# A change to a kernel

A Trainium2 kernel in raw Bass. Each change is traced through the code before it is run; then its result is given, and at the end why.

## The inputs

From the reference program:

~~~python
kernel_name = 'mk_seq_postln_d1_jaxref_r8_b9e803'
~~~

The reference program's inputs, by name, type and shape:

~~~text
L0_attn_input_embeds: bfloat16 [4, 1024, 128]
L0_attn_Wq: bfloat16 [1024, 128]
L0_attn_bq: bfloat16 [1024]
L0_attn_Wk: bfloat16 [1024, 128]
L0_attn_bk: bfloat16 [1024]
L0_attn_Wv: bfloat16 [1024, 128]
L0_attn_bv: bfloat16 [1024]
L0_attn_Wo: bfloat16 [128, 1024]
L0_attn_bo: bfloat16 [128]
L0_ffn_w12: float32 [8, 256, 128]
L0_ffn_w3: float32 [8, 128, 128]
L0_ffn_shared_w1: float32 [512, 128]
L0_ffn_shared_w2: float32 [512, 128]
L0_ffn_shared_w3: float32 [128, 512]
L0_ffn_router_w: float32 [8, 128]
L0_ffn_expert_bias: float32 [8]
~~~

## The kernel

This version passes the check below. Parts that the changes do not touch are left out, as marked.

~~~python
from contextlib import ExitStack
import numpy as np
import concourse.bass as bass
from concourse import mybir
F32 = mybir.dt.float32
F32R = mybir.dt.float32r
BF16 = mybir.dt.bfloat16
ALU = mybir.AluOpType
ACT = mybir.ActivationFunctionType
AX = mybir.AxisListType
P = 128
NB, S, D = 4, 1024, 128
NH, DH = 16, 64
PAIRS = NH // 2
NT = NB * S // P
KT = S // P
NE, FH = 8, 128
NSH = 4
NBLK = NE + NSH
GT = 4
NG = NT // GT
EPS = 1e-5
SCALE = DH ** -0.5
BODIES = NB * PAIRS // 2
LEAD = 12
PBUF = 8
HALF = 512
PRO_EVACS = 11
CHAIN = NE + 3
BODY_EVACS = 16
EVAC_AT = 0
PV_AT = {5: (0, 1), 6: (2, 3), 7: (4, 5)}
PV_LATE = {0: (6,), 1: (7,)}
ODD = ({0: ("q", 0), 2: ("q", 1), 4: ("k", 0), 6: ("k", 1), 10: ("m", 0)}, {2: ("v", 0), 4: ("v", 1), 10: ("m", 0)})
V_SLOT = 1
SC = 1
ORDER = ((1, 0, 2), (1, 0, 2))
def odd_products(t, last):
    kept = {kind: True for kind in "qkvm"}
    if last:
        kept["q"] = kept["k"] = False
        if t >= V_SLOT + 2 - 0 or t == 2:
            kept["v"] = False
        if t == 3:
            kept["v"] = kept["m"] = False
    return {s: x for s, x in ODD[t % 2].items() if kept[x[0]]}
def is_static(x):
    return isinstance(x, int)
def build(nc, a, out):
    ctx = ExitStack()
    with ctx:
        def sb(name, shape, dt):
            return ctx.enter_context(nc.sbuf_tensor(name, shape, dt))
        def sem(name):
            return ctx.enter_context(nc.semaphore(name))
        ARENA = NT * NH * DH
# ... lines 57 to 63 left out
        x1 = xT[:].rearrange("p (t d) -> p t d", t=NT)
        xtok = sb("xtok", [P, NT, D], BF16)
        wqkv = sb("wqkv", [P, 3, NH * DH], BF16)
        wq, wk, wv = (wqkv[:, k, :] for k in range(3))
        bq = sb("bq", [P, PAIRS], BF16)
        bk = sb("bk", [P, PAIRS], BF16)
        bqf = sb("bqf", [P, PAIRS], F32)
        bkf = sb("bkf", [P, PAIRS], F32)
        bv = sb("bv", [1, NH * DH], BF16)
        bo = sb("bo", [1, D], BF16)
        wo = sb("wo", [P, PAIRS, D], BF16)
        w3 = wqkv[:].rearrange("p a n -> p (a n)").bitcast(F32).rearrange("p (b d) -> p b d", b=NBLK)
        w_hi = sb("w_hi", [P, 2 * NBLK, FH], F32R)
        w_lo = sb("w_lo", [P, 2 * NBLK, FH], F32R)
        rw = sb("rw", [P, 3, NE], BF16)
        rw_rest = sb("rw_rest", [P, 2, NE], F32)
        ebias = sb("ebias", [P, NE], F32)
        earlier = sb("earlier", [P, NE, NE], F32)
        cos = sb("cos", [P, S], BF16)
        sin = sb("sin", [P, S], BF16)
        ident = sb("ident", [P, P], BF16)
        ones = sb("ones", [1, P], BF16)
        eps = sb("eps", [P, GT], F32)
        power = sb("power", [P, GT], F32)
        qk_aug = sb("qk_aug", [P, 2, 2, 2, S], BF16)
        q_aug, k_aug = qk_aug[:, :, :, 0, :], qk_aug[:, :, :, 1, :]
        qk_raw = sb("qk_raw", [P, 2, S], BF16)
        qk_swap = sb("qk_swap", [P, 2, S], BF16)
        qk_cos = sb("qk_cos", [P, 2, S], BF16)
        qk_rope = sb("qk_rope", [P, 2, S], BF16)
# ... lines 94 to 99 left out
        recip = sb("recip", [P, 2, KT], F32)
        aug_f = qk_aug[:].rearrange("p a b k s -> p (a b k s)").bitcast(F32)
        raw_w = sb("raw_w", [P, 2 * NBLK, FH], F32)
        sum1 = sb("sum1", [P, GT, D], F32)
        attn_tr = qk_raw
        stat = sb("stat", [P, GT, 6], F32)
        spacer = sb("spacer", [P, 1], F32)
        mv = sb("mv", [P, GT, 2], F32)
        var = sb("var", [P, GT], F32)
        rstd = sb("rstd", [P, GT], F32)
        shift = sb("shift", [P, GT], F32)
        x1T = sb("x1T", [P, NB * S], F32R)
        x1Tb = qk_cos[:].rearrange("p a s -> p (a s)")
        sig, sel, rank, gate = (
            qk_rope[:].rearrange("p a s -> p (a s)").bitcast(F32)[:, NT * NE * k:NT * NE * (k + 1)]
            .rearrange("p (t e) -> p t e", t=NT) for k in range(4))
        above = aug_f[:, 0:NT * NE * NE].rearrange("p (t e f) -> p t e f", t=NT, e=NE)
        equal = aug_f[:, NT * NE * NE:2 * NT * NE * NE].rearrange("p (t e f) -> p t e f", t=NT, e=NE)
        silu = prob[:].rearrange("p a s -> p (a s)").bitcast(F32)[:, 0:1024].rearrange("p (a s) -> p a s", a=2)
        acc = sb("acc", [P, 2, D], F32)
        pS = ctx.enter_context(nc.psum_tensor("pS", [P, 2, 512], F32))
        pY = ctx.enter_context(nc.psum_tensor("pY", [P, 2, 512], F32))
        ring = ctx.enter_context(nc.psum_tensor("ring", [P, 2, 1024], F32))
        odd = pY[:, 1, :]
        o_view = pY[:, 0, 0:4 * (DH + 1)].rearrange("p (q c) -> p q c", q=4)
        odd_m = pY[0:2 * KT, 1, 0:P // 2].bitcast(BF16)
        ld_qk = sem("ld_qk")
        ld_v = sem("ld_v")
        ld_rope = sem("ld_rope")
        ld_w = sem("ld_w")
        ld_b = sem("ld_b")
        ld_w3 = sem("ld_w3")
        ld_id = sem("ld_id")
        aug_zero = sem("aug_zero")
        memz = [sem("zeros_even"), sem("zeros_odd")]
        consts = sem("consts")
        bias_f = sem("bias_f")
        score_full = sem("score_full")
# ... lines 138 to 145 left out
        scaled = sem("scaled")
# ... lines 147 to 156 left out
        w_split = sem("w_split")
        r_split = sem("r_split")
        tr_full = sem("tr_full")
        tr_done = sem("tr_done")
        y_full = sem("y_full")
        sum1_done = sem("sum1_done")
# ... lines 163 to 173 left out
        rt = sem("rt")
# ... lines 175 to 182 left out
        BLOCKS = [(0, 64), (32, 96)]
        MROW = [32, 0]
        ZROW = 34
        @block.sync
        def _(sp):
# ... lines 188 to 191 left out
            sp.dma_start(wk, a["wkT"]).then_inc(ld_qk, 16)
            sp.dma_start(cos[:], a["cos"]).then_inc(ld_rope, 16)
            sp.dma_start(sin[:], a["sin"]).then_inc(ld_rope, 16)
            sp.dma_start(wv, a["wvT"]).then_inc(ld_v, 16)
            sp.dma_start(bv[:], a["bv"]).then_inc(ld_v, 16)
            sp.dma_start(ident[:], a["ident"]).then_inc(ld_id, 16)
            def swap():
                for r in range(2):
                    sp.dma_start(qk_swap[64 * r:64 * r + 64, :, :],
                                 qk_raw[64 - 64 * r:128 - 64 * r, :, :]).then_inc(swap_in, 16)
            def spread(par, old=True):
                for h in range(2):
                    for b in BLOCKS[h]:
                        sp.dma_start(qk_aug[b:b + 32, par, h, :, :],
                                     qk_rope[b:b + 32, :, :]).then_inc(aug_in, 16)
                if old:
                    for h in range(2):
                        sp.dma_start(q_aug[MROW[h]:MROW[h] + 2, par, h, :],
                                     k_aug[ZROW:ZROW + 2, par, 0, :]).then_inc(aug_in, 16)
            def maxima(par, h):
                sp.dma_start(q_aug[MROW[h]:MROW[h] + 2, par, h, :], nmax_t[:]).then_inc(mrow_in, 16)
# ... lines 213 to 215 left out
            sp.wait_ge(rope0, 8)
            spread(0, old=False)
            sp.dma_start(xT[:, S:], a["xT"][:, S:]).then_inc(ld_qk, 16)
            sp.wait_ge(bias_done, 2)
            swap()
            sp.wait_ge(misc_done, PRO_EVACS)
            maxima(0, 0)
            sp.dma_start(xtok[:], a["xtok"]).then_inc(ld_b, 16)
            sp.dma_start(bo[:], a["bo"]).then_inc(ld_b, 16)
            sp.dma_start(wo[:], a["woT"]).then_inc(ld_b, 16)
            sp.dma_start(raw_w[:], a["w_upT"]).then_inc(ld_w, 16)
            sp.dma_start(raw_rw[:], a["rwT"]).then_inc(ld_b, 16)
            sp.dma_start(ebias[:], a["ebias"]).then_inc(ld_b, 16)
            sp.dma_start(earlier[:], a["earlier"]).then_inc(ld_b, 16)
            def body(j, last=False):
                evacs = j * BODY_EVACS + PRO_EVACS
                for t in range(4):
                    g = j * 4 + t
                    n = j * 2 + t // 2
                    order = sorted(odd_products(t, last).items())
                    if t % 2 == 0 and not (last and t == 2):
                        if not (is_static(j) and j == 0 and t == 0):
                            sp.wait_ge(st_full, g * 16)
                        sp.wait_ge(rope_done, n * 2 + 2)
                        spread((t // 2 + 1) % 2)
                    for i, (_, (kind, _)) in enumerate(order):
                        if kind == "m":
                            sp.wait_ge(misc_done, evacs + i + 1)
                            maxima(((t + 1) % 4) // 2, (t + 1) % 2)
                    evacs = evacs + len(order)
                    if t % 2 == 0 and not last:
                        sp.wait_ge(bias_done, n * 2 + 4)
                        swap()
# ... lines 249 to 260 left out
        def _(pe):
            def score_mm(r, par, h, q, half):
                mm = pe.matmul(ring[:, r, half * 512:half * 512 + 512], q_aug[:, par, h, q * P:q * P + P],
                               k_aug[:, par, h, half * 512:half * 512 + 512], start=True, stop=True)
                if half:
                    mm.then_inc(score_full, 1)
            def qk_mm(kind, half, n_b, n_p):
                w = wq if kind == "q" else wk
                pe.matmul(odd, w[:, bass.ts(n_p, P)], xT[:, bass.ds(n_b * S + half * 512, 512)],
                          start=True, stop=True).then_inc(misc_full, 1)
            def v_mm(half, n_b, n_p):
                for k in range(4):
                    o = pY[:, 1, k * P:k * P + P]
                    pe.matmul(o, xT[:, bass.ds(n_b * S + half * 512 + k * P, P)], wv[:, bass.ts(n_p, P)],
                              start=True, stop=False, skip_group_check=True)
                    mm = pe.matmul(o, ones[:], bv[:, bass.ts(n_p, P)], start=False, stop=True,
                                   skip_group_check=True)
                mm.then_inc(misc_full, 1)
            def max_tr(head_par):
                pe.transpose(odd_m, nmax_hl[:, head_par, :], ident[:]).then_inc(misc_full, 1)
            def pv_mm(par, h, qh, kt):
                for q in range(4):
                    mm = pe.matmul(o_view[:, q, :], prob[:, kt, q * P:q * P + P], vt[:, par, kt, h, :],
                                   start=(kt == 0 and q == 0), stop=(kt == KT - 1), skip_group_check=True)
                mm.then_inc(pv_done, 1)
            pe.wait_ge(ld_qk, 80)
            qk_mm("q", 0, 0, 0)
# ... lines 288 to 309 left out
            pe.wait_ge(ld_qk, 96)
            def body(j, last=False):
                evacs = j * BODY_EVACS + PRO_EVACS
                for t in range(4):
                    g = j * 4 + t
                    par, h = t // 2, t % 2
                    extra = odd_products(t, last)
                    for s in range(16):
                        qh, kt = s // 8, s % 8
                        e = g * 16 + s
                        begin = is_static(j) and j == 0 and t == 0
                        if s == 0:
                            pe.wait_ge(mrow_in, g * 16 + 16)
                        if not (begin and s < 2):
                            pe.wait_ge(exp_done, e - 1)
                        pe.matmul(pS[:, s % 2, :], k_aug[:, par, h, kt * P:kt * P + P],
                                  q_aug[:, par, h, qh * HALF:qh * HALF + HALF],
                                  start=True, stop=True).then_inc(st_full, 1)
                        def scores():
                            m = 8 * t + s // 2 + LEAD
                            if s % 2 == SC and not (last and m >= 32):
                                t1 = (m // 8) % 4
                                if t1 % 2 == 0 and m % 8 == 0:
                                    pe.wait_ge(aug_in, (j * 2 + t // 2) * 96 + 160)
                                pe.wait_ge(max_done, j * 32 + m - 1)
                                for half in range(2):
                                    score_mm(m % 2, t1 // 2, t1 % 2, m % 8, half)
                        def products():
                            if not (begin and qh == 0):
                                tp = (t - 1) % 4 if qh == 0 else t
                                for k in PV_LATE.get(kt, ()):
                                    pv_mm(tp // 2, tp % 2, 1 - qh, k)
                            for k in PV_AT.get(kt, ()):
                                if k == 0 and not (begin and qh == 0):
                                    pe.wait_ge(out_copied, g * 2 + qh)
                                pv_mm(par, h, qh, k)
                        def odd_product():
                            nonlocal evacs
                            if s in extra:
                                kind, half = extra[s]
                                if kind == "m":
                                    pe.wait_ge(hl_done, g + 2)
                                pe.wait_ge(misc_done, evacs)
                                evacs = evacs + 1
                                if kind == "m":
                                    max_tr((t + 1) % 2)
                                elif kind == "v":
                                    if t < 2:
                                        v_mm(half, j // 4, j % 4 * 2 + 1)
                                    else:
                                        v_mm(half, (j + 1) // 4, (j + 1) % 4 * 2)
                                else:
                                    qk_mm(kind, half, (j + 1) // 4, (j + 1) % 4 * 2 + t // 2)
                        for step in ORDER[s % 2]:
                            (scores, products, odd_product)[step]()
                if last:
                    for i, late in sorted(PV_LATE.items()):
                        pe.wait_ge(exp_done, g * 16 + 15 + i)
                        for k in late:
                            pv_mm(1, 1, 1, k)
            body(0)
            with pe.Fori(1, BODIES - 1) as j:
                body(j)
            body(BODIES - 1, True)
            pe.wait_ge(scaled, NB * NH)
            pe.wait_ge(ld_b, 96)
            def b1_tr(T, r):
                for c in range(PAIRS):
                    mm = pe.matmul(ring[:, r, c * P:c * P + P], attn_t[:, T, c * P:c * P + P], ident[:],
                                   start=True, stop=True, skip_group_check=True)
                mm.then_inc(tr_full, 1)
            def b1_proj(T, r):
                for c in range(PAIRS):
                    pe.matmul(pY[:, r, 0:D], attn_tr[:, r, c * P:c * P + P], wo[:, c, :],
                              start=(c == 0), stop=False)
                pe.matmul(pY[:, r, 0:D], ones[:], bo[:], start=False, stop=True).then_inc(y_full, 1)
            pe.wait_ge(max_done, NB * NH * KT)
            pe.wait_ge(misc_done, (BODIES - 1) * BODY_EVACS + PRO_EVACS + 5)
            b1_tr(0, 0)
            def x1_tr():
                for u in range(GT):
                    mm = pe.matmul(pS[:, 0, u * P:u * P + P], x1[:, x1_at[0] * GT + u, :], ident[:],
                                   start=True, stop=True, skip_group_check=True)
                mm.then_inc(x1t_full, 1)
            x1_at = [0]
            def router(G):
                pe.wait_ge(x1t_b, G + 1)
                for u in range(GT):
                    for part in range(3):
                        mm = pe.matmul(pS[:, 1, bass.ds((G * GT + u) * NE, NE)],
                                       x1Tb[:, u * P:u * P + P], rw[:, part, :],
                                       start=(part == 0), stop=(part == 2), skip_group_check=True)
                mm.then_inc(logit_full, 1)
            def b1_group(G, last=False):
                begin = is_static(G) and G == 0
                for u in range(GT):
                    T = G * GT + u
                    if not (last and u == GT - 1):
                        if not (begin and u == 0):
                            pe.wait_ge(tr_done, T)
                        b1_tr(T + 1, (u + 1) % 2)
                    if u == 0 and not (is_static(G) and G < 2):
                        router(G - 2)
                    if u == 2 and not begin:
                        pe.wait_ge(x1_done, G)
                        x1_at[0] = G - 1
                        x1_tr()
                    pe.wait_ge(tr_done, T + 1)
                    if not (begin and u < 2):
                        pe.wait_ge(sum1_done, T - 1)
                    b1_proj(T, u % 2)
            pe.wait_ge(r_split, 5)
            b1_group(0)
            b1_group(1)
            with pe.Fori(2, NG - 1) as G:
                b1_group(G)
            b1_group(NG - 1, True)
            router(NG - 2)
            pe.wait_ge(x1_done, NG)
            x1_at[0] = NG - 1
            x1_tr()
            router(NG - 1)
            pe.wait_ge(w_split, 2)
            pe.wait_ge(ld_w3, 16)
            pe.wait_ge(x1t_r, NG)
            pe.wait_ge(x1t_b, NG)
            pe.wait_ge(eneg_done, 1)
            pe.wait_ge(sum1_done, NT)
            Y = [pY[:, 0, :], pY[:, 1, :], ring[:, 1, 512:1024]]
            H = [(pS[:, 0, :], pS[:, 1, :]), (ring[:, 0, 0:512], ring[:, 0, 512:1024])]
            def ffn_up(G, c, first):
                i = G * NBLK + c
                for k in range(2):
                    if not (first and c < 2):
                        pe.wait_ge((silu_done, hid_done)[k], i - 1)
                    b = 2 * c + k
                    for part in range(2):
                        mm = pe.matmul(H[c % 2][k], (w_hi, w_lo)[part][:, b, :], x1T[:, bass.ts(G, 512)],
                                       start=(part == 0), stop=(part == 1))
                mm.then_inc(h_full, 1)
            def ffn_down(G, c, gp, first):
                u, part = c // 3, c % 3
                if not (first and u == 0):
                    pe.wait_ge(ac, (G * GT + u - 1) * CHAIN + (4, 8, 9)[part])
                for b in range(4):
                    blk = part * 4 + b
                    o = Y[part][:, b * D:b * D + D] if part < 2 else Y[2][:, 0:D]
                    mm = pe.matmul(o, hid[:, gp, blk, u * P:u * P + P], w3[:, blk, :],
                                   start=(part < 2 or b == 0), stop=(part < 2 or b == 3),
                                   skip_group_check=True)
                mm.then_inc(yp_full, 1)
            def ffn_group(G, gp, first=False, second=False):
                for c in range(NBLK):
                    ffn_up(G, c, first)
                    if not first:
                        if c == 0:
                            pe.wait_ge(hid_done, G * NBLK)
                        ffn_down(G - 1, c, 1 - gp, second)
            ffn_group(0, 0, True)
            ffn_group(1, 1, False, True)
            with pe.Fori(1, NG // 2) as i:
                ffn_group(i * 2, 0)
                ffn_group(i * 2 + 1, 1)
            pe.wait_ge(hid_done, NG * NBLK)
            for c in range(NBLK):
                ffn_down(NG - 1, c, 1, False)
        @block.vector
        def _(dve):
            def aug_ones(h):
                dve.memset(k_aug[MROW[h]:MROW[h] + 2, :, h, :], 1.0).then_inc(aug_zero, 1)
# ... lines 480 to 492 left out
            for k in range(2):
                dve.wait_ge(misc_done, 2 * k + 2)
                dve.tensor_scalar(qk_raw[:, k, :], qk_raw[:, k, :], (bqf, bkf)[k][:, 0:1], None,
                                  ALU.add).then_inc(rope0, 1)
            for k in range(2):
                dve.wait_ge(rope0, k + 1)
                dve.tensor_tensor(qk_cos[:, k, :], qk_raw[:, k, :], cos[:], ALU.mult).then_inc(rope0, 1)
            aug_ones(1)
            dve.wait_ge(swap_in, 32)
            for k in range(2):
                dve.tensor_tensor(qk_swap[:, k, :], qk_swap[:, k, :], sin[:], ALU.mult).then_inc(rope0, 1)
            for k in range(2):
                dve.wait_ge(rope0, 5 + k)
                dve.tensor_tensor(qk_rope[:, k, :], qk_cos[:, k, :], qk_swap[:, k, :], ALU.add).then_inc(rope0, 1)
            def row_max(r, hp, q, count):
                dve.wait_ge(score_full, count)
                dve.tensor_reduce(nmax[:, hp, q:q + 1], ring[:, r, :], AX.X, ALU.max,
                                  negate=True).then_inc(max_done, 1)
            def split_max(hp, head):
                dve.wait_ge(max_done, head * 8 + 8)
                dve.tensor_copy(nmax_hl[:, hp, 0:KT], nmax[:, hp, :]).then_inc(hi_done, 1)
                dve.wait_ge(hi_done, head + 1)
                dve.tensor_tensor(nmax_hl[:, hp, KT:2 * KT], nmax[:, hp, :], nmax_hl[:, hp, 0:KT],
                                  ALU.subtract).then_inc(hl_done, 1)
            def copy_out(g, hp, half, first):
                dve.wait_ge(pv_done, g * 16 + half * 8 + 8)
                if half == 0 and not first:
                    dve.wait_ge(scaled, g - 1)
                dve.tensor_copy(o_sum[:, hp, 4 * half:4 * half + 4, :], o_view).then_inc(out_copied, 1)
            def reciprocals(g, hp):
                dve.wait_ge(out_copied, g * 2 + 2)
                dve.reciprocal(recip[:, hp, :], o_sum[:, hp, :, DH]).then_inc(rec_done, 1)
            for m in range(LEAD):
                if m == KT:
                    split_max(0, 0)
                row_max(m % 2, m // 8, m % 8, m + 1)
            def body(j, last=False):
                for t in range(4):
                    g = j * 4 + t
                    begin = is_static(j) and j == 0 and t == 0
                    for u in range(KT):
                        m = 8 * t + u + LEAD
                        if not (last and m >= 32):
                            row_max(m % 2, (m // 8) % 2, m % 8, j * 32 + m + 1)
                        if u == 0 and not begin:
                            copy_out(g - 1, (t + 1) % 2, 1, False)
                        if u == 1 and not begin:
                            reciprocals(g - 1, (t + 1) % 2)
                        if u == 3 and not (last and t == 3):
                            split_max((t + 1) % 2, g + 1)
                        if u == 4:
                            copy_out(g, t % 2, 0, is_static(j) and g < 2)
                if last:
                    copy_out(g, 1, 1, False)
                    reciprocals(g, 1)
            body(0)
            with dve.Fori(1, BODIES - 1) as j:
                body(j)
            body(BODIES - 1, True)
            dve.wait_ge(ld_b, 96)
            dve.tensor_copy(rw[:, 0, :], raw_rw[:]).then_inc(r_split, 1)
            dve.wait_ge(r_split, 1)
            dve.tensor_tensor(rw_rest[:, 0, :], raw_rw[:], rw[:, 0, :], ALU.subtract).then_inc(r_split, 1)
            dve.wait_ge(r_split, 2)
            dve.tensor_copy(rw[:, 1, :], rw_rest[:, 0, :]).then_inc(r_split, 1)
            dve.wait_ge(r_split, 3)
            dve.tensor_tensor(rw_rest[:, 1, :], rw_rest[:, 0, :], rw[:, 1, :], ALU.subtract).then_inc(r_split, 1)
            dve.wait_ge(r_split, 4)
            dve.tensor_copy(rw[:, 2, :], rw_rest[:, 1, :]).then_inc(r_split, 1)
            dve.wait_ge(w_split, 2)
            def x1tb_evac(G):
                dve.wait_ge(x1t_r, G + 1)
                if not (is_static(G) and G == 0):
                    dve.wait_ge(logit_full, G)
                dve.tensor_copy(x1Tb[:, 0:512], pS[:, 0, :]).then_inc(x1t_b, 1)
            def moments(count):
                dve.wait_ge(stat_done, count * GT)
                dve.memset(spacer[:], 0.0)
                for u in range(GT):
                    ins = dve.bn_aggr(mv[:, u, :], stat[:, u, :])
                ins.then_inc(mv_done, 1)
            def shifts(count):
                dve.wait_ge(rstd_done, count)
                dve.scalar_tensor_tensor(shift[:], mv[:, :, 0], -1.0, rstd[:], ALU.mult,
                                         ALU.mult).then_inc(shift_done, 1)
                dve.wait_ge(shift_done, count)
            def b1_stat(G, u):
                dve.wait_ge(sum1_done, G * GT + u + 1)
                dve.bn_stats(stat[:, u, :], sum1[:, u, :]).then_inc(stat_done, 1)
            def b1_group(G):
                if not (is_static(G) and G == 0):
                    dve.wait_ge(x1_done, G)
                for u in range(GT):
                    dve.wait_ge(y_full, G * GT + u + 1)
                    dve.tensor_tensor(sum1[:, u, :], pY[:, u % 2, 0:D], xtok[:, G * GT + u, :],
                                      ALU.add).then_inc(sum1_done, 1)
                    if u:
                        b1_stat(G, u - 1)
                b1_stat(G, GT - 1)
                moments(G + 1)
                if not (is_static(G) and G == 0):
                    x1tb_evac(G - 1)
                shifts(G + 1)
                for u in range(GT):
                    ins = dve.tensor_scalar(x1[:, G * GT + u, :], sum1[:, u, :], rstd[:, u:u + 1],
                                            shift[:, u:u + 1], ALU.mult, ALU.add)
                ins.then_inc(x1_done, 1)
            b1_group(0)
# ... lines 601 to 603 left out
            Y = [pY[:, 0, :], pY[:, 1, :], ring[:, 1, 512:1024]]
            H2 = [pS[:, 1, :], ring[:, 0, 512:1024]]
            def up(G, c, gp):
                i = G * NBLK + c
                dve.wait_ge(h_full, i + 1)
                dve.wait_ge(silu_done, i + 1)
                dve.tensor_tensor(hid[:, gp, c, :], silu[:, c % 2, :], H2[c % 2], ALU.mult).then_inc(hid_done, 1)
            def down(G, c, gp, first):
                u, part = c // 3, c % 3
                T = G * GT + u
                n = T * CHAIN
                dve.wait_ge(yp_full, T * 3 + part + 1)
                if part < 2:
                    for b in range(4):
                        e = part * 4 + b
                        y, weight = Y[part][:, b * D:b * D + D], gate[:, T, e:e + 1]
                        if e > 1:
                            dve.wait_ge(ac, n + e - 1)
                        if e == 1:
                            ins = dve.tensor_scalar(acc[:, 1, :], y, weight, None, ALU.mult)
                        else:
                            ins = dve.scalar_tensor_tensor(acc[:, e % 2, :], y, weight,
                                                           x1[:, T, :] if e == 0 else acc[:, e % 2, :],
                                                           ALU.mult, ALU.add)
                        ins.then_inc(ac, 1)
                else:
                    dve.wait_ge(ac, n + NE - 1)
                    dve.tensor_tensor(acc[:, 0, :], Y[2][:, 0:D], acc[:, 0, :], ALU.add).then_inc(ac, 1)
                    if u == 0 and not first:
                        dve.wait_ge(stored[gp], G // 2 * 16)
                    dve.wait_ge(ac, n + NE + 1)
                    dve.tensor_tensor(sum2[:, gp, u, :], acc[:, 0, :], acc[:, 1, :], ALU.add).then_inc(ac, 1)
                    dve.wait_ge(ac, n + NE + 2)
                    dve.bn_stats(stat[:, u, :], sum2[:, gp, u, :]).then_inc(ac, 1)
                    if u == GT - 1:
                        dve.wait_ge(ac, n + CHAIN)
                        dve.memset(spacer[:], 0.0)
                        for v in range(GT):
                            ins = dve.bn_aggr(mv[:, v, :], stat[:, v, :])
                        ins.then_inc(mv_done, 1)
            def finish(G, gp):
                shifts(NG + G + 1)
                for u in range(GT):
                    ins = dve.tensor_scalar(sum2[:, gp, u, :], sum2[:, gp, u, :], rstd[:, u:u + 1],
                                            shift[:, u:u + 1], ALU.mult, ALU.add)
                ins.then_inc(out_ready, 1)
            def group(G, gp, first=False, done=False):
                for c in range(NBLK):
                    up(G, c, gp)
                    if not first:
                        down(G - 1, c, 1 - gp, is_static(G) and G < 3)
                    if done and c == 1:
                        finish(G - 2, gp)
            mine = sel.unsqueeze(3).to_broadcast([P, NT, NE, NE])
            other = sel.unsqueeze(2).to_broadcast([P, NT, NE, NE])
            routing = [
                lambda: dve.tensor_scalar(rank, sig, 1.0, None, ALU.add),
                lambda: dve.reciprocal(sig, rank),
                lambda: dve.tensor_tensor(sel, sig, ebias[:].unsqueeze(1).to_broadcast([P, NT, NE]), ALU.add),
                lambda: dve.tensor_tensor(above, other, mine, ALU.is_gt),
                lambda: dve.tensor_tensor(equal, other, mine, ALU.is_equal),
                lambda: dve.tensor_tensor(equal, equal, earlier[:].unsqueeze(1).to_broadcast([P, NT, NE, NE]),
                                          ALU.mult),
                lambda: dve.tensor_tensor(above, above, equal, ALU.add),
                lambda: dve.tensor_reduce(rank, above, AX.X, ALU.add),
                lambda: dve.scalar_tensor_tensor(gate, rank, 1.5, sig, ALU.is_lt, ALU.mult),
            ]
            dve.wait_ge(eneg_done, 1)
            for c in range(NBLK):
                up(0, c, 0)
                if c < len(routing):
                    if c:
                        dve.wait_ge(rt, c)
                    routing[c]().then_inc(rt, 1)
            dve.wait_ge(rt, len(routing))
            group(1, 1)
            group(2, 0, done=True)
            group(3, 1, done=True)
            with dve.Fori(2, NG // 2) as i:
                group(i * 2, 0, done=True)
                group(i * 2 + 1, 1, done=True)
            finish(NG - 2, 0)
            for c in range(NBLK):
                down(NG - 1, c, 1, False)
            finish(NG - 1, 1)
        @block.scalar
        def _(act):
            def evac(kind, half, par):
                if kind == "m":
                    act.activation(nmax_t[:], odd_m, ACT.Copy).then_inc(misc_done, 1)
                elif kind == "v":
                    act.activation(vt[:, par, 4 * half:4 * half + 4, :, 0:DH],
                                   odd.rearrange("p (k h c) -> p k h c", k=4, h=2),
                                   ACT.Copy).then_inc(misc_done, 1)
                else:
                    act.activation(qk_raw[:, 0 if kind == "q" else 1, half * 512:half * 512 + 512], odd,
                                   ACT.Copy).then_inc(misc_done, 1)
            pro = ([("q", 0), ("q", 1), ("k", 0), ("k", 1), ("v", 0), ("v", 1)]
                   + [("q", 0), ("q", 1), ("k", 0), ("k", 1), ("m", 0)])
            for i, (kind, half) in enumerate(pro):
# ... lines 704 to 709 left out
                evac(kind, half, 0)
            def body(j, last=False):
                evacs = j * BODY_EVACS + PRO_EVACS
                for t in range(4):
                    g = j * 4 + t
                    n = j * 2 + t // 2
                    extra = odd_products(t, last)
                    for s in range(16):
                        e = g * 16 + s
                        if not (is_static(j) and j == 0 and t == 0 and s < PBUF):
                            act.wait_ge(pv_done, e - PBUF + 1)
                        act.wait_ge(st_full, e + 1)
                        act.activation(prob[:, s % PBUF, :], pS[:, s % 2, :], ACT.Exp,
                                       scale=SCALE).then_inc(exp_done, 1)
                        if s - EVAC_AT in extra:
                            kind, half = extra[s - EVAC_AT]
                            evacs = evacs + 1
                            if kind == "q" and half == 0:
                                act.wait_ge(cos_done, n * 2 + 2)
                                act.wait_ge(swap_in, n * 32 + 64)
                            if kind == "v" and half == 0 and not (is_static(j) and j == 0 and t < 2):
                                act.wait_ge(pv_done, (g - V_SLOT) * 16)
                            if kind == "m":
                                act.wait_ge(mrow_in, g * 16 + 16)
                            act.wait_ge(misc_full, evacs)
                            evac(kind, half, (t // 2 + 1) % 2)
# ... lines 736 to 738 left out
            body(BODIES - 1, True)
            act.wait_ge(cos_done, 2 * (NB * PAIRS - 1))
            act.wait_ge(swap_in, 32 * NB * PAIRS)
            def x1t_evac(G):
                act.wait_ge(x1t_full, G + 1)
                act.activation(x1T[:, bass.ts(G, 512)], pS[:, 0, :], ACT.Copy).then_inc(x1t_r, 1)
            def b1_group(G):
                for u in range(GT):
                    act.wait_ge(tr_full, G * GT + u + 1)
                    if not (is_static(G) and G == 0 and u < 2):
                        act.wait_ge(y_full, G * GT + u - 1)
                    act.activation(attn_tr[:, u % 2, :], ring[:, u % 2, :], ACT.Copy).then_inc(tr_done, 1)
                    if u == 3 and not (is_static(G) and G == 0):
                        x1t_evac(G - 1)
            b1_group(0)
            b1_group(1)
            with act.Fori(2, NG) as G:
                b1_group(G)
            x1t_evac(NG - 1)
            act.wait_ge(logit_full, NG)
            act.activation(sig.rearrange("p t e -> p (t e)"), pS[:, 1, 0:NT * NE], ACT.Exp,
                           scale=-1.0).then_inc(eneg_done, 1)
            H1 = [pS[:, 0, :], ring[:, 0, 0:512]]
            def group(G, first=False):
                for c in range(NBLK):
                    i = G * NBLK + c
                    act.wait_ge(h_full, i + 1)
                    if not (first and c < 2):
                        act.wait_ge(hid_done, i - 1)
                    act.activation(silu[:, c % 2, :], H1[c % 2], ACT.Silu).then_inc(silu_done, 1)
            group(0, True)
            group(1)
            with act.Fori(1, NG // 2) as i:
# ... lines 772 to 774 left out
        def _(pool):
            def scale(g, hp):
                pool.wait_ge(rec_done, g + 1)
                at = g // NH * (KT * NH * DH) + g % NH * DH
                to = arena[:, bass.ds(at, KT * NH * DH)].rearrange("p (q c) -> p q c", q=KT)[:, :, 0:DH]
                pool.tensor_tensor(to, o_sum[:, hp, :, 0:DH], recip[:, hp, :].unsqueeze(2).to_broadcast([P, KT, DH]),
                                   ALU.mult).then_inc(scaled, 1)
            def rotate(n, first):
                col = n % PAIRS
                for k in range(2):
                    pool.tensor_tensor(qk_raw[:, k, :], qk_raw[:, k, :],
                                       (bq, bk)[k][:, bass.ds(col, 1)].to_broadcast([P, S]),
                                       ALU.add).then_inc(bias_done, 1)
                if not is_static(n):
                    scale(n * 2 - 5, 1)
                for k in range(2):
                    pool.wait_ge(bias_done, (n - 1) * 2 + 1 + k)
                    pool.tensor_tensor(qk_cos[:, k, :], qk_raw[:, k, :], cos[:], ALU.mult).then_inc(cos_done, 1)
                pool.wait_ge(swap_in, n * 32 + 32)
                for k in range(2):
                    pool.tensor_tensor(qk_swap[:, k, :], qk_swap[:, k, :], sin[:], ALU.mult).then_inc(sin_done, 1)
                if first:
                    pool.wait_ge(aug_in, 64)
                else:
                    pool.wait_ge(aug_in, n * 96 - 32)
                for k in range(2):
                    pool.wait_ge(cos_done, (n - 1) * 2 + 1 + k)
                    pool.wait_ge(sin_done, (n - 1) * 2 + 1 + k)
                    pool.tensor_tensor(qk_rope[:, k, :], qk_cos[:, k, :], qk_swap[:, k, :],
                                       ALU.add).then_inc(rope_done, 1)
            pool.memset(qk_aug[:, 1].rearrange("p b k s -> p (b k s)").bitcast(F32), 0.0).then_inc(memz[1], 1)
            pool.wait_ge(ld_rope, 32)
# ... lines 807 to 809 left out
            def pair(n):
                pool.wait_ge(misc_done, (n - 2) * (BODY_EVACS // 2) + PRO_EVACS + 4)
                pool.wait_ge(rope_done, (n - 2) * 2 + 2)
                rotate(n, False)
                scale(n * 2 - 4, 0)
            pair(2)
            with pool.Fori(3, NB * PAIRS) as n:
                pair(n)
            for g in range(NB * NH - 5, NB * NH - 2):
                scale(g, g % 2)
            pool.wait_ge(ld_w, 16)
            pool.tensor_copy(w_hi[:], raw_w[:]).then_inc(w_split, 1)
            pool.wait_ge(w_split, 1)
            pool.tensor_tensor(w_lo[:], raw_w[:], w_hi[:].bitcast(F32), ALU.subtract).then_inc(w_split, 1)
            for g in range(NB * NH - 2, NB * NH):
                scale(g, g % 2)
            with pool.Fori(0, 2 * NG) as G:
                pool.wait_ge(mv_done, G + 1)
                pool.tensor_tensor(var[:], mv[:, :, 1], eps[:], ALU.add).then_inc(var_done, 1)
                pool.wait_ge(var_done, G + 1)
                pool.tensor_tensor(rstd[:], var[:], power[:], ALU.pow).then_inc(rstd_done, 1)
_IN = ["xT", "xtok", "wqT", "wkT", "wvT", "bqT", "bkT", "bv", "bo", "woT", "w_upT", "w_downT", "rwT",
       "ebias", "cos", "sin", "ident", "earlier"]
def kernel(L0_attn_input_embeds, L0_attn_Wq, L0_attn_bq, L0_attn_Wk, L0_attn_bk, L0_attn_Wv, L0_attn_bv,
           L0_attn_Wo, L0_attn_bo, L0_ffn_w12, L0_ffn_w3, L0_ffn_shared_w1, L0_ffn_shared_w2,
           L0_ffn_shared_w3, L0_ffn_router_w, L0_ffn_expert_bias):
    import concourse.bacc as bacc
    from concourse.bass_utils import run_bass_kernel_spmd
    x = np.asarray(L0_attn_input_embeds).reshape(NB * S, D)
    bf16 = x.dtype
    freq = (1.0 / 10000.0 ** (np.arange(0, DH, 2, dtype=np.float32) / np.float32(DH))).astype(np.float32)
    angle = freq[:, None] * np.arange(S, dtype=np.float32)[None, :]
    cos, sin = np.cos(angle), np.sin(angle)
    w12 = np.asarray(L0_ffn_w12).reshape(2 * NE, FH, D)
    sw = np.stack([np.asarray(L0_ffn_shared_w1).reshape(NSH, FH, D),
                   np.asarray(L0_ffn_shared_w2).reshape(NSH, FH, D)], axis=1).reshape(2 * NSH, FH, D)
    sw3 = np.asarray(L0_ffn_shared_w3).reshape(D, NSH, FH).transpose(1, 0, 2)
    col = np.arange(NH * DH).reshape(PAIRS, 2, 2, DH // 2).transpose(0, 2, 1, 3).reshape(-1)
    host = {
        "xT": x.T,
        "xtok": x.reshape(NT, P, D).transpose(1, 0, 2),
        "wqT": np.asarray(L0_attn_Wq)[col].T,
        "wkT": np.asarray(L0_attn_Wk)[col].T,
        "wvT": np.asarray(L0_attn_Wv).T,
        "bqT": np.asarray(L0_attn_bq)[col].reshape(PAIRS, P).T,
        "bkT": np.asarray(L0_attn_bk)[col].reshape(PAIRS, P).T,
        "bv": np.asarray(L0_attn_bv).reshape(1, NH * DH),
        "bo": np.asarray(L0_attn_bo).reshape(1, D),
        "woT": np.asarray(L0_attn_Wo).T.reshape(PAIRS, P, D).transpose(1, 0, 2),
        "w_upT": np.concatenate([w12, sw]).transpose(2, 0, 1),
        "w_downT": np.concatenate([np.asarray(L0_ffn_w3), sw3]).transpose(2, 0, 1),
        "rwT": np.asarray(L0_ffn_router_w).T,
        "ebias": np.broadcast_to(np.asarray(L0_ffn_expert_bias)[None, :], (P, NE)),
        "cos": np.concatenate([cos] * 4).astype(bf16),
        "sin": np.concatenate([-sin, -sin, sin, sin]).astype(bf16),
        "ident": np.eye(P, dtype=np.float32).astype(bf16),
        "earlier": np.broadcast_to(np.tril(np.ones((NE, NE), np.float32), -1), (P, NE, NE)),
    }
    nc = bacc.Bacc("TRN2", target_bir_lowering=False, num_devices=1)
    arrays, aps = {}, {}
    for name in _IN:
        arr = np.ascontiguousarray(host[name])
        arrays["in_" + name] = arr
        aps[name] = nc.dram_tensor("in_" + name, arr.shape, mybir.dt.from_np(arr.dtype), kind="ExternalInput").ap()
    out = nc.dram_tensor("out_dram", (NB * S, D), F32, kind="ExternalOutput").ap()
    build(nc, aps, out.rearrange("(t p) d -> p t d", p=P))
    r = run_bass_kernel_spmd(nc, [arrays], core_ids=[0])
    return r.results[0]["out_dram"].reshape(NB, S, D)
~~~

## The check

Each version is built for the chip and then run in the instruction-level simulator with its race detector on. The run must end, and the outputs must be finite and agree with the reference within bounds. A version can fail by a data race, a semaphore race, a deadlock, NaN or inf, wrong values, a read of memory that it has not written, or a refusal by the build. The simulator fills memory that was never written with NaN and refuses most reads of bytes that still belong to an earlier tile. The race detector takes semaphore waits and drains, with what follows from them, as order. Queue order serves between TensorE's matmuls and transposes, except in the row-tile case below; on another engine it does not order a compute instruction's write after an earlier compute instruction's read, whatever the distance. It also counts as data races, when nothing orders them, two engines on one PSUM bank and 32-partition quadrant, reads included; two matmuls from different row tiles of one tiling mode into one bank and quadrant; and two Pool instructions in which different Q7 cores both read or both write the same 16 partitions, the cores being counted from each operand's start partition. A wait on an engine's compute instruction covers its earlier compute instructions. Most reads of SBUF or PSUM bytes last written under another tensor's name are refused, padding included.

## Change 1, to the kernel above

~~~diff
--- before.py
+++ after.py
@@ -122,6 +122,7 @@
         ring = ctx.enter_context(nc.psum_tensor("ring", [P, 2, 1024], F32))
         odd = pY[:, 1, :]
         o_view = pY[:, 0, 0:4 * (DH + 1)].rearrange("p (q c) -> p q c", q=4)
+        projected = [pY[:, u % 2, u // 2 * D:u // 2 * D + D] for u in range(GT)]
         odd_m = pY[0:2 * KT, 1, 0:P // 2].bitcast(BF16)
         ld_qk = sem("ld_qk")
         ld_v = sem("ld_v")
@@ -371,18 +372,19 @@
             with pe.Fori(1, BODIES - 1) as j:
                 body(j)
             body(BODIES - 1, True)
-            pe.wait_ge(scaled, NB * NH)
+            pe.wait_ge(scaled, NH)
             pe.wait_ge(ld_b, 96)
             def b1_tr(T, r):
                 for c in range(PAIRS):
                     mm = pe.matmul(ring[:, r, c * P:c * P + P], attn_t[:, T, c * P:c * P + P], ident[:],
                                    start=True, stop=True, skip_group_check=True)
                 mm.then_inc(tr_full, 1)
-            def b1_proj(T, r):
+            def b1_proj(u):
+                o = projected[u]
                 for c in range(PAIRS):
-                    pe.matmul(pY[:, r, 0:D], attn_tr[:, r, c * P:c * P + P], wo[:, c, :],
-                              start=(c == 0), stop=False)
-                pe.matmul(pY[:, r, 0:D], ones[:], bo[:], start=False, stop=True).then_inc(y_full, 1)
+                    pe.matmul(o, attn_tr[:, u % 2, c * P:c * P + P], wo[:, c, :],
+                              start=(c == 0), stop=False, skip_group_check=True)
+                pe.matmul(o, ones[:], bo[:], start=False, stop=True, skip_group_check=True).then_inc(y_full, 1)
             pe.wait_ge(max_done, NB * NH * KT)
             pe.wait_ge(misc_done, (BODIES - 1) * BODY_EVACS + PRO_EVACS + 5)
             b1_tr(0, 0)
@@ -402,22 +404,23 @@
                 mm.then_inc(logit_full, 1)
             def b1_group(G, last=False):
                 begin = is_static(G) and G == 0
+                pe.wait_ge(scaled, NB * NH if last else ((G + 1) // 2 + 1) * NH)
                 for u in range(GT):
                     T = G * GT + u
                     if not (last and u == GT - 1):
                         if not (begin and u == 0):
                             pe.wait_ge(tr_done, T)
                         b1_tr(T + 1, (u + 1) % 2)
-                    if u == 0 and not (is_static(G) and G < 2):
+                    if u == 2 and not (is_static(G) and G < 2):
                         router(G - 2)
                     if u == 2 and not begin:
                         pe.wait_ge(x1_done, G)
                         x1_at[0] = G - 1
                         x1_tr()
                     pe.wait_ge(tr_done, T + 1)
-                    if not (begin and u < 2):
-                        pe.wait_ge(sum1_done, T - 1)
-                    b1_proj(T, u % 2)
+                    if not begin:
+                        pe.wait_ge(sum1_done, T - 3)
+                    b1_proj(u)
             pe.wait_ge(r_split, 5)
             b1_group(0)
             b1_group(1)
@@ -559,7 +562,6 @@
             dve.tensor_tensor(rw_rest[:, 1, :], rw_rest[:, 0, :], rw[:, 1, :], ALU.subtract).then_inc(r_split, 1)
             dve.wait_ge(r_split, 4)
             dve.tensor_copy(rw[:, 2, :], rw_rest[:, 1, :]).then_inc(r_split, 1)
-            dve.wait_ge(w_split, 2)
             def x1tb_evac(G):
                 dve.wait_ge(x1t_r, G + 1)
                 if not (is_static(G) and G == 0):
@@ -584,7 +586,7 @@
                     dve.wait_ge(x1_done, G)
                 for u in range(GT):
                     dve.wait_ge(y_full, G * GT + u + 1)
-                    dve.tensor_tensor(sum1[:, u, :], pY[:, u % 2, 0:D], xtok[:, G * GT + u, :],
+                    dve.tensor_tensor(sum1[:, u, :], projected[u], xtok[:, G * GT + u, :],
                                       ALU.add).then_inc(sum1_done, 1)
                     if u:
                         b1_stat(G, u - 1)
~~~

### Trace

1. Hunks, in order.
- `projected[u] = pY[:, u % 2, u // 2 * D : u // 2 * D + D]`: four fp32 views in the two banks of `pY`.
- TensorE: `pe.wait_ge(scaled, NB * NH)` becomes `scaled >= NH`. `b1_proj` writes `projected[u]`, reads `attn_tr[:, u % 2]`, gains `skip_group_check=True`.
- TensorE `b1_group`: a new `scaled` wait at the head; `router(G - 2)` moves from `u == 0` to `u == 2`; the `sum1_done` wait goes from `T - 1` (skipped for `begin and u < 2`) to `T - 3` (skipped for all of `begin`).
- VectorE: `dve.wait_ge(w_split, 2)` is removed.
- VectorE: the `sum1` add reads `projected[u]`.

2. Layout of `projected`. `pY` is `[P, 2, 512]` fp32, so each `pY[:, r, :]` is 2 KiB per partition, one bank. u=0: bank 0, columns 0..127. u=1: bank 1, 0..127. u=2: bank 0, 128..255. u=3: bank 1, 128..255. All span 128 partitions, so all four quadrants. The columns are in range, the dtype is four bytes, and each view is written by `b1_proj(u)` under the name `pY` before the add, which waits `y_full >= G * GT + u + 1`. Tiles T and T-2 now use different columns of the same bank.

3. Does the new `sum1_done` wait keep TensorE and VectorE off one bank? The writer is `b1_proj(u)` for tile T, in bank `u % 2`. The readers are `dve.tensor_tensor(sum1[:, u, :], projected[u], ...)`, each adding 1 to `sum1_done`, so the read of tile T raises it to T+1. The last read of the same bank before `b1_proj` of T is that of tile T-2, finished when `sum1_done >= T - 1`: the old wait. The new wait `T - 3` covers only tile T-4, the last reader of the same columns.
The Trainium skill, page "PSUM — Partial Sum Buffer", states that two engines on one bank and quadrant at once collide even on disjoint columns, and that guards must go by bank, not address. The check counts this as a data race.

4. Group 0 by hand (`begin` true, no `sum1_done` wait at all).
- u=0: `b1_tr(1, 1)`, wait `tr_done >= 1`, `b1_proj(0)` into bank 0, `y_full` = 1. VectorE then reads bank 0, columns 0..127.
- u=1: wait `tr_done >= 1`, `b1_tr(2, 0)`, wait `tr_done >= 2`, `b1_proj(1)` into bank 1.
- u=2: wait `tr_done >= 2`, `b1_tr(3, 1)`; `router` and `x1_tr` are both skipped; wait `tr_done >= 3`; `b1_proj(2)` into bank 0, columns 128..255.
Does `tr_done >= 3` carry the VectorE read of tile 0? The third ScalarE copy waits `tr_full >= 3` and `y_full >= 1`, both raised by TensorE. The VectorE counts that TensorE holds by then, `max_done`, those behind `scaled`, and `r_split >= 5` among them, all come from instructions before `b1_group(0)` on VectorE. In the other direction the read of tile 0 waits only `y_full >= 1`, not 3. So the write of tile 2 and the read of tile 0 touch bank 0 with no order either way. Tile 3 against tile 1 in bank 1 is the same case.

5. Later groups. G=1, u=0, T=4: wait `sum1_done >= 1`; the read of tile 2 in bank 0 needs 3, unordered. u=1, T=5: wait 2, needs 4. u=2, T=6: `x1_done >= 1` covers tiles 0..3, the wait gives 3, and the read of tile 4 needs 5. Middle, G=4, T=17: wait 14, needs 16. Last, T=31: wait 28, needs 30. The gap recurs on every tile from 2 on.

6. Written-bits. `b1_proj(2)` opens with `start=True` and clears the bits of bank 0, not the data; group 0 of that bank has ended, since matmuls finish in order. Columns 0..127 keep tile 0's sum, and each group restarts with its own `start`, so the values hold.

7. The weaker `scaled` waits, against `attn_t`. `scale(g, hp)` writes at `g // NH * (KT * NH * DH)`, batch `g // 16`, which is tiles 8b..8b+7; the line that defines `attn_t` over `arena` is left out. `b1_tr(0, 0)` needs batch 0: 16. Group G transposes up to tile 4G+4. G=0: tile 4, batch 0, wait 16. G=1: tile 8, batch 1, wait 32. G=2: tile 12, wait 32. G=3: tile 16, wait 48. G=5: tile 24, wait 64. G=6: tile 28, wait `(7 // 2 + 1) * 16` = 64. Last: 64. Each wait meets its batch, provided the scales run in order of g; the rotate calls are partly left out.

8. What else did `scaled >= 64` order? `o_view` lies in `pY` bank 0, columns 0..259. The last `copy_out(63, 1, 1, False)` reads it after `pv_done >= 1024`; it precedes `reciprocals(63)` and so scale 63, which the old wait carried. Now `max_done >= 512` comes from `row_max` at t=2, u=3 of the last body (m=31), earlier than that copy. But `pe.wait_ge(r_split, 5)` stands before `b1_group(0)`, and the `r_split` instructions follow the last `copy_out` on VectorE; a wait on an engine's compute instruction covers its earlier compute instructions. `b1_proj(0)` is thus ordered after that read. Bank 1 (`odd`) is closed by the unchanged `misc_done` wait, and `ring` by `max_done`.
`x1` aliases `xT`, last read by TensorE in the body; VectorE writes it after `y_full`, which follows those matmuls.

9. The moved `router(G - 2)`. It waits `x1t_b >= G - 1`, raised by `x1tb_evac(G - 2)` in VectorE group G-1, which needs `x1t_r >= G - 1` and `logit_full >= G - 2`, the latter from TensorE group G-1. No cycle forms. The next `x1tb_evac(G - 1)` overwrites `x1Tb` only after `logit_full >= G - 1`. `x1_tr` into `pS` bank 0 waits `x1_done >= G`, which follows `x1tb_evac(G - 2)` on VectorE, itself after the ScalarE read through `x1t_r`. The router writes `pS` bank 1, read only after `logit_full >= NG`.

10. The removed `w_split >= 2` on VectorE. It ordered VectorE after earlier Pool work, such as reads of `qk_cos` under `x1Tb`. `moments(1)` leads to `shifts(1)`, which waits `rstd_done >= 1`; Pool raises that after both `w_split` instructions and the last two scales. `x1tb_evac(0)` comes in group 1, after that wait. Before it VectorE writes only `sum1`, `stat`, `spacer` and `mv`, tensors of their own; Pool first reads `mv` after `mv_done`. After its `pair` loop Pool needs only `ld_w`, `rec_done` and its own `w_split` to arrive there, so this removal costs nothing.

11. Weighing. Steps 7 to 10 close on printed waits. Steps 3 to 5 do not: from tile 2 on, the TensorE write of `projected[u]` shares bank and quadrants with the VectorE read of tile T-2, and no semaphore orders them on any schedule. The first instance is `b1_proj(2)` in group 0 against the `sum1` add of tile 0. The added `skip_group_check=True` and in-bank views give no printed ground for a refusal. The forecast is a data race, a PSUM bank conflict in `pY` bank 0.

Verdict before the run: it fails with a data race (chance of passing: 3 in 100).

### Result

The version failed with a data race.

~~~text
PsumBankConflict: PSUM bank conflict (core 0): PE WRITE(pY) and the earlier DVE READ(pY) both use PSUM bank 2, partitions 0-31, and nothing orders them: the earlier instruction is DVE instruction #855 and engine PE is only synchronized with DVE instructions through #854.
Prior Instruction I-4227 : DVE TensorTensor wait:S[y_full]>=1 out=[dt.float32@sum1_set:[[512, 128], [1, 128]]] in=[dt.float32@pY_set:[[1024, 128], [1, 128]], dt.bfloat16@xtok_set:[[4096, 128], [1, 128]]] op=AluOpType.add  update:S[sum1_done]++1
Current Instruction I-2401 :  PE Matmult wait:S[tr_done]>=3 out=[dt.float32@pY_set+128:[[1024, 128], [1, 128]]] in=[dt.bfloat16@wo_set:[[1024, 128], [1, 128]], dt.bfloat16@qk_raw_set:[[2048, 128], [1, 128]]] start_tensor_calc=True stop_tensor_calc=False tile_size=(128, 128) tile_position=(0, 0) 
~~~

## Trying a fix

Steps 3 and 4 found it: the PE write at `pY_set+128` behind `tr_done>=3` is `b1_proj(2)`. The read at `pY_set`, DVE instruction #855, is tile 0's `sum1` add. Both use bank 2, and PE is synchronized only through #854. The bank's last reader, tile T-2, needs `sum1_done >= T - 1`.

~~~diff
--- before.py
+++ after.py
@@ -419,6 +419,6 @@
                         x1_tr()
                     pe.wait_ge(tr_done, T + 1)
-                    if not begin:
-                        pe.wait_ge(sum1_done, T - 3)
+                    if not (begin and u < 2):
+                        pe.wait_ge(sum1_done, T - 1)
                     b1_proj(u)
             pe.wait_ge(r_split, 5)
~~~

Tile 2 now waits for count 1, tile 3 for count 2, and every later tile for the add of T-2, so both banks of `pY` are covered. Of TensorE's work, the add of T-2 needs only what is already issued, so no cycle forms. The four views, the split `scaled` waits, the moved router and the removed `w_split` wait stay. Their order closes on printed lines; the aliases in the left-out arena lines are the remaining risk. Chance of passing: 90 in 100.

The patched version passed the check.

The run confirms that nothing else in the change failed the check once `sum1_done >= T - 1` stood again; the patched version was not run on a chip. The patch cures the fault by ordering each write after its bank's last reader. It gives up the run-ahead that `T - 3` allowed, so the four views in two banks bring no looser wait. No other printed place has this slip.

## Why change 1 failed

The deciding rule is in the Trainium skill, page "PSUM — Partial Sum Buffer": two engines must not use one bank and quadrant at once, even at different addresses. Before the change, tiles T and T-2 shared a bank too, behind `pe.wait_ge(sum1_done, T - 1)`.

By that page an overlap on a chip raises `PSUM_COLLISION` and can give the reader wrong data; not run on a chip.

The trace in hindsight. Steps 3 and 4 decided it, and both hold. Step 5's claim that the gap recurs "on every tile from 2 on" also survives a recount: in the last group only the `b1_tr` block is skipped at u=3, and no tile is exempt. Step 10's list, "writes only `sum1`, `stat`, `spacer` and `mv`", holds up to the `rstd_done` wait in `shifts(1)`; `shift` and `x1` are written after that wait.

Step 7 rested on the left-out definition of `attn_t` and on Pool lines that are partly left out. The patched version keeps the `scaled` waits, the moved router and the `w_split` removal, and it passed, so the run bears out what steps 7 to 10 concluded for the check.

To carry over. When PSUM outputs are repacked into different columns of one bank and the TensorE wait on the reader is loosened, recount the wait against the last VectorE or ScalarE access to that bank in the same 32-partition quadrants, not to those columns. Include the first trip, where the wait may be skipped.
